# A change to a kernel

A Trainium2 kernel in raw Bass. Each change is traced through the code before it is run; then its result is given, and at the end why.

## The inputs

From the reference program:

~~~python
kernel_name = 'mk_hybrid_d1_jaxref_r8_fc5d6f'
~~~

The reference program's inputs, by name, type and shape:

~~~text
L0_attn_a_x: float32 [1, 2048, 128]
L0_attn_a_adaptive_scale: float32 [16]
L0_attn_a_Wq: float32 [1024, 128]
L0_attn_a_bq: float32 [1024]
L0_attn_a_Wk: float32 [1024, 128]
L0_attn_a_bk: float32 [1024]
L0_attn_a_Wv: float32 [1024, 128]
L0_attn_a_bv: float32 [1024]
L0_attn_a_Wo: float32 [128, 1024]
L0_attn_a_bo: float32 [128]
L0_attn_a_gamma: float32 [128]
L0_attn_a_beta: float32 [128]
L0_attn_b_w_aq: float32 [128, 8, 128]
L0_attn_b_w_ak: float32 [128, 8, 128]
L0_attn_b_w_av: float32 [128, 8, 128]
L0_attn_b_w_ao: float32 [8, 128, 128]
L0_ffn_W1: float32 [128, 512]
L0_ffn_b1: float32 [512]
L0_ffn_W2: float32 [512, 128]
L0_ffn_b2: float32 [128]
~~~

## The kernel

This version passes the check below. Parts that the changes do not touch are left out, as marked.

~~~python
from contextlib import ExitStack
import numpy as np
import concourse.bass as bass
from concourse import mybir
F32 = mybir.dt.float32
F32R = mybir.dt.float32r
F16 = mybir.dt.float16
I32 = mybir.dt.int32
ALU = mybir.AluOpType
ACT = mybir.ActivationFunctionType
X_AXIS = mybir.AxisListType.X
P = 128
T = 2048
D = 128
TILES = T // P
BLK = 512
BLOCKS = T // BLK
BT = BLK // P
# ... lines 19 to 37 left out
HB, DB = 8, 128
# ... lines 39 to 41 left out
ITER_B = HB // 2
UNITS_B = 2 * BLOCKS
# ... lines 44 to 46 left out
SLOTS_B = 4
PR_SLOTS_B = 3
# ... lines 49 to 53 left out
ROW_UNIT = 2.0 ** 15
# ... lines 55 to 61 left out
    hs, qb = divmod(ul, BLOCKS)
# ... lines 63 to 87 left out
    for qb, steps in enumerate(PLAN_B):
        for step, words in enumerate(steps):
# ... lines 90 to 107 left out
    hs, qb = divmod(ul, BLOCKS)
    items = []
    for item in ITEMS_OF_PLAN_B[qb, step]:
# ... lines 111 to 113 left out
        if item[0] in ("turned", "output") and first and ul == 0:
# ... lines 115 to 119 left out
def target_unit(ul, target):
    hs, qb = divmod(ul, BLOCKS)
    return (hs + (target < qb)) * BLOCKS + target
def count_items(items_of, units, steps_of, last=False):
    return sum(len(items_of(ul, s, False, last)) for ul in range(units) for s in range(steps_of(ul)))
# ... lines 125 to 132 left out
ROWS_LEAD_B = 5 * BLOCKS + BT
LEAD_B = ROWS_LEAD_B + 1 + 2 * BT + 1
# ... lines 135 to 138 left out
    for it in range(ITER_A):
        for ul in range(UNITS_A):
# ... lines 141 to 152 left out
PLACES_B = [(it, ul, step) for it in range(ITER_B) for ul in range(UNITS_B) for step in range(steps_b(ul % BLOCKS))]
def number_items_b():
    items_at, rows_of, values_of, n = {}, {0: ROWS_LEAD_B, 1: LEAD_B - 1}, {0: VALUES_AT[BLOCKS - 1]}, LEAD_B
    for g, (it, ul, step) in enumerate(PLACES_B):
        items_at[g] = []
        for item in ring_items_b(ul, step, it == 0, it == ITER_B - 1):
# ... lines 159 to 165 left out
ITEMS_B, ROWS_OF_B, VALUES_OF_B, END_B = number_items_b()
# ... lines 167 to 172 left out
def projects_before(g, delay):
    if g < delay:
        return []
    it, ul, step = PLACES_B[g - delay]
    return [(it * 2 + ul // BLOCKS, n, item[1]) for n, item in ITEMS_B[g - delay] if item[0] == "project"]
def build(nc, x, adaptive_scale, Wq, bq, Wk, bk, Wv, bv, Wo, bo, gamma, beta,
          w_aq, w_ak, w_av, w_ao, W1, b1, W2, b2, rope_cos, rope_sin, out):
    ctx = ExitStack()
    with ctx:
        def sb(name, shape, dt=F32):
            return ctx.enter_context(nc.sbuf_tensor(name, shape, dt))
        def pb(name, shape):
            return ctx.enter_context(nc.psum_tensor(name, shape, F32))
        def sem(name):
            return ctx.enter_context(nc.semaphore(name))
        X = sb("X", [P, TILES, D])
# ... lines 189 to 192 left out
        PBUF = sb("PBUF", [P, 3 * 2 * BLK])
# ... lines 194 to 203 left out
        lifts_b = sb("lifts_b", [P, HB])
# ... lines 205 to 208 left out
        PR = sb("PR", [P, 2, 2 * BLK])
# ... lines 210 to 227 left out
        ATL = sb("ATL", [P, BLK], F16)
# ... lines 229 to 232 left out
        ident = sb("ident", [P, P])
# ... lines 234 to 245 left out
        maxes = sb("maxes", [P, BT, BLOCKS])
        negmax = sb("negmax", [P, BT])
# ... lines 248 to 252 left out
        vexp = sb("vexp", [P, 1])
        vup = sb("vup", [P, 1])
        vdown = sb("vdown", [P, 1])
        KH16, KL16, QH16, QL16 = ([sb(f"{name}16_{i}", [P, T], F16) for i in range(2)]
                                  for name in ("KH", "KL", "QH", "QL"))
# ... lines 258 to 265 stand in the diff
        braw = F[0:HA, 1, 0:P]
        sraw = F[:, 1, P:P + HA]
        WH, WL = (SHARED[:, i * HA * WCOL // 2:(i + 1) * HA * WCOL // 2].bitcast(F16).rearrange(
            "p (h c) -> p h c", c=WCOL) for i in range(2))
        QKB = SHARED[:, HA * WCOL:HA * WCOL + HA]
# ... lines 271 to 273 left out
        XH, XL = XNT[:, 0:T // 2].bitcast(F16), XNT[:, T // 2:T].bitcast(F16)
# ... lines 275 to 280 left out
        PA = PAB[:, 0:half_ab].bitcast(F16).rearrange("p (s q) -> p s q", s=SLOTS_A)
        PB = PAB[:, half_ab:2 * half_ab].bitcast(F16).rearrange("p (s q) -> p s q", s=SLOTS_A)
        VBS = PAB[:, :].bitcast(F16).rearrange("p (a t c) -> p a t c", a=2, c=VB)
# ... lines 284 to 286 left out
        PRB = [PR[:, 0, 0:BLK], PR[:, 0, BLK:2 * BLK], PBUF[:, 4 * BLK:5 * BLK]]
        PAH = PBUF[:, 0:2 * BLK].bitcast(F16).rearrange("p (s q) -> p s q", s=SLOTS_B)
        PAL = PBUF[:, 2 * BLK:4 * BLK].bitcast(F16).rearrange("p (s q) -> p s q", s=SLOTS_B)
# ... lines 290 to 298 left out
        RING = [pb(f"RING{i}", [P, BLK]) for i in range(2)]
# ... lines 300 to 302 left out
        QUARTER = [ST[i // 2][:, (i % 2) * BLK:(i % 2 + 1) * BLK] for i in range(4)]
        SB = [QUARTER[0], QUARTER[1]]
        OB = [(O[0], QUARTER[2]), (O[1], QUARTER[2])]
        TURN_B = [O[0], QUARTER[0], QUARTER[1], O[0]]
        RING3B = [RING[0], RING[1], QUARTER[3]]
# ... lines 308 to 325 left out
        chain = sem("chain")
# ... lines 327 to 371 left out
        def phase(n):
            s = Phase()
            s.ring_put = sem(f"ring_put_{n}")
            s.ring_taken = sem(f"ring_taken_{n}")
            s.rope_summed = sem(f"rope_summed_{n}")
            s.high_ready = sem(f"high_ready_{n}")
            s.operands_ready = sem(f"operands_ready_{n}")
            s.max_ready = sem(f"max_ready_{n}")
# ... lines 380 to 389 stand in the diff
        def move_queries(eng, hs, blk):
            q = slice(blk * BLK, (blk + 1) * BLK)
            high, low = HS[:, blk, :], LS[:, blk, :]
            for dst, src in ((QL16[hs][0:DA, q], high[0:DA, :]), (QL16[hs][DA:P, q], low[0:DA, :]),
# ... lines 394 to 403 left out
        def _(sp):
# ... lines 405 to 422 left out
            sp.wait_ge(sa.ring_taken, 1)
            move_queries(sp, 0, 0)
            for blk in range(1, BLOCKS):
                sp.wait_ge(sa.ring_taken, blk + 1)
# ... lines 427 to 429 left out
            wait(sp, wt_put, 8)
# ... lines 431 to 433 left out
            for g in range(ITER_A * G_A):
                head = g // STEPS_A // BLOCKS
                for n, item in ITEMS_A[g]:
                    if item[0] == "project":
                        sp.wait_ge(sa.ring_taken, n + 1)
                        wait(sp, sa.scores, head * BLOCKS * STEPS_A)
                        move_keys(sp, (head + 1) % 2, item[1], parts_moved)
                        move_queries(sp, (head + 1) % 2, item[1])
            wait(sp, sa.ring_taken, END_A)
# ... lines 443 to 446 left out
            for b in range(BLOCKS):
                wait(sp, x_ready, BLOCKS + b + 1)
                sp.dma_start(oout[:, b * BT:(b + 1) * BT, :], X[:, b * BT:(b + 1) * BT, :]).then_inc(out_done, 16)
            wait(sp, out_done, 16 * BLOCKS)
        @block.gpsimd
        def _(pool):
            tick = [0]
            def link(ins):
                tick[0] += 1
                ins.then_inc(pchain, 1)
                pool.wait_ge(pchain, tick[0])
            link(pool.memset(ident[:, :], 0.0))
            pool.affine_select(out=ident[:, :], in_=ident[:, :], compare_op=ALU.not_equal, fill=1.0, base=0,
                               pattern=[[-1, P]], channel_multiplier=1).then_inc(consts, 1)
            link(pool.memset(mask_raw, 0.0))
            pool.affine_select(out=mask_raw[:, 0, :], in_=mask_raw[:, 0, :], compare_op=ALU.is_ge, fill=MASKED,
                               base=0, pattern=[[-1, P]], channel_multiplier=1)
            pool.affine_select(out=mask_raw[:, 1, :], in_=mask_raw[:, 1, :], compare_op=ALU.is_ge, fill=MASKED,
                               base=0, pattern=[[1, P]], channel_multiplier=-1).then_inc(consts, 1)
# ... lines 466 to 474 stand in the diff
            ins.then_inc(consts, 1)
            pool.memset(VP[:, :, :, 0:V1_AT], 1.0).then_inc(ones_set, 1)
            for i in range(4):
                pool.wait_ge(wh_ready, i + 1)
# ... lines 479 to 483 left out
            pool.tensor_tensor(bv_wide, bv_col[:, :].unsqueeze(2).broadcast_to((P, 8, P)),
                               vup[:, 0:1].unsqueeze(2).broadcast_to((P, 8, P)), ALU.mult).then_inc(bv_ready, 1)
            def p_low(step, g):
                pool.wait_ge(sa.exps, g + 1)
                wait(pool, sa.pv, g - SLOTS_A + 1)
# ... lines 489 to 493 left out
            pool.tensor_tensor(XN[:, :, :], XN[:, :, :], bo_b[:, :].unsqueeze(1).broadcast_to((P, TILES, D)),
                               ALU.add).then_inc(xbo, 1)
            pool.tensor_tensor(X[:, :, :], X[:, :, :], beta_b[:, :].unsqueeze(1).broadcast_to((P, TILES, D)),
                               ALU.add).then_inc(xbo, 1)
# ... lines 498 to 500 left out
            def scale_weights_b(head):
# ... lines 502 to 506 left out
                pool.tensor_tensor(wb_tmp[:, head % 2, 2 * DB:3 * DB], WVB[:, head, :],
                                   b_up[:, at:at + 1].broadcast_to((P, DB)), ALU.mult).then_inc(wb_put, 1)
# ... lines 509 to 522 left out
            def add_b2(r, b):
                pool.wait_ge(xn_ready, (1 + 2 * r) * BLOCKS + b + 1)
                a = X[:, b * BT:(b + 1) * BT, :]
                pool.tensor_tensor(a, a, b2_b[:, :].unsqueeze(1).broadcast_to((P, BT, D)), ALU.add).then_inc(xb2, 1)
# ... lines 527 to 534 left out
            def rope_sum_b(j, item, f, swap):
                pool.wait_ge(sbb.ring_taken, item + 1)
                pool.tensor_tensor(f, f, swap, ALU.add).then_inc(sbb.rope_summed, 1)
# ... lines 538 to 551 left out
            for g, (it, ul, step) in enumerate(PLACES_B):
                c0 = max(0, step - BT * (ul % BLOCKS)) * P
                pool.wait_ge(sbb.exps, g + 1)
                wait(pool, sbb.pv, g - SLOTS_B + 1)
                pool.tensor_tensor(PAL[:, g % SLOTS_B, c0:BLK], PRB[g % PR_SLOTS_B][:, c0:BLK],
                                   PAH[:, g % SLOTS_B, c0:BLK], ALU.subtract).then_inc(p_low_ready_b, 1)
# ... lines 558 to 569 left out
        def _(act):
# ... lines 571 to 575 left out
            def transposed_block(n, bank):
                act.wait_ge(xnt_put, n + 1)
                b = n % BLOCKS
                act.activation(XNT[:, b * BLK:(b + 1) * BLK], bank, ACT.Copy).then_inc(xnt_ready, 1)
# ... lines 580 to 625 left out
            def square_b(i):
# ... lines 627 to 631 left out
                else:
                    act.wait_ge(wt_act, 2)
                    act.activation(wo_squares[:, :], WoT.rearrange("p j c -> p (j c)"), ACT.Square,
                                   scale=float(np.sqrt(D))).then_inc(b_squared, 1)
            for g in range(ITER_A * G_A):
                u, step = divmod(g, STEPS_A)
                wait(act, p_low_ready, g - PR_SLOTS + 1)
                act.wait_ge(sa.scores, g + 1)
                head = u // BLOCKS
                scale = exp_scale[:, head:head + 1]
                act.activation(PRA[g % PR_SLOTS], ST[step % 2][:, :], ACT.Exp, scale=scale)
                wait(act, sa.pv, g - SLOTS_A + 1)
                act.activation(PA[:, step % SLOTS_A, :], ST[step % 2][:, :], ACT.Exp, scale=scale
                               ).then_inc(sa.exps, 1)
                if (u, step) in SQUARES_AT:
                    square_b(SQUARES_AT.index((u, step)))
                if (u, step) == (4, 4):
                    act.wait_ge(b_scaled, 1)
                    act.activation(WOH[:, :, :], WoT, ACT.Copy, scale=b_up[:, OUT_A:OUT_A + 1]).then_inc(wo_high, 1)
            def relu(r, b, j):
                n = (r * BLOCKS + b) * CH + j
                act.wait_ge(hid_put, n + 1)
                wait(act, ffn_put, r * BLOCKS + b - 1)
# ... lines 655 to 659 left out
            def high_weights_b(head):
                act.wait_ge(wb_put, head + 1)
                act.activation(WHB[:, head, :], wb_tmp[:, head % 2, :], ACT.Copy).then_inc(wb_high, 1)
# ... lines 663 to 697 left out
            def high_part_b(hs, j, index, scores_before, f):
                act.wait_ge(sbb.rope_summed, index + 1)
                wait(act, sbb.scores, scores_before)
                q = slice(j // 2 * BLK, (j // 2 + 1) * BLK)
                high = (QH16, KH16)[j % 2]
                act.activation(high[hs][:, q], f, ACT.Copy).then_inc(sbb.high_ready, 1)
            def values_high_b(hs, part, bank, item):
                act.wait_ge(sbb.ring_put, item + 1)
                act.activation(VBS[:, hs, part * BT:(part + 1) * BT, V1B_AT:V2B_AT],
                               bank[:, :].rearrange("p (t c) -> p t c", c=DB), ACT.Copy).then_inc(vb_high, 1)
            def lead_part(j):
                high_part_b(0, j, j, 0, F_LEAD[j % 4])
            def lead_values(part):
                n = VALUES_AT[part]
                values_high_b(0, part, RING3B[n % 3], n)
# ... lines 713 to 733 left out
            for g, (it, ul, step) in enumerate(PLACES_B):
                hs, qb = divmod(ul, BLOCKS)
                head = it * 2 + hs
                c0 = max(0, step - BT * qb) * P
# ... lines 738 to 747 stand in the diff
                if head + 2 < HB and (qb, step) == (2, 10):
                    high_weights_b(head + 2)
                if g == len(PLACES_B) - TILES + 3:
                    for b in range(2):
# ... lines 752 to 755 left out
            def last_block(b):
                act.wait_ge(xnt_put, 3 * BLOCKS + b - 1)
                act.activation(XNT[:, b * BLK:(b + 1) * BLK], O[0][:, :], ACT.Copy).then_inc(xnt_ready, 1)
# ... lines 759 to 766 left out
        def _(dve):
            tick = [0]
            def link(ins):
                ins.then_inc(chain, 1)
                tick[0] += 1
                dve.wait_ge(chain, tick[0])
            def statistics(n, b, src):
                for i in range(BT):
                    ins = dve.bn_stats(stats[:, i, :], src[:, b * BT + i, :])
                link(ins)
# ... lines 777 to 794 left out
            def scale_and_shift(n):
# ... lines 796 to 799 left out
                dve.scalar_tensor_tensor(shift[:, slot, :], meanvar[:, slot, :, 0], -1.0, rstd[:, slot, :],
                                         ALU.mult, ALU.mult).then_inc(shift_ready, 1)
# ... lines 802 to 850 left out
            dve.tensor_reduce(vsum[:, :], PR[:, 0, :], X_AXIS, ALU.add).then_inc(vsum_ready, 1)
            def power_of_two():
# ... lines 853 to 856 left out
                dve.tensor_scalar(vup[:, :].bitcast(I32), vexp[:, :].bitcast(I32), -1.0, float(204 << 23),
                                  ALU.mult, ALU.add).then_inc(vscale_ready, 1)
                dve.tensor_scalar(vdown[:, :].bitcast(I32), vexp[:, :].bitcast(I32), 1.0, float(50 << 23),
                                  ALU.mult, ALU.add).then_inc(vscale_ready, 1)
# ... lines 861 to 865 left out
            for i in range(4):
                dve.wait_ge(wt_put, i + 1)
                dve.tensor_tensor(w_scaled[:, i * 4:i * 4 + 4, :].rearrange("p h (a c) -> p h a c", c=DA),
                                  QUARTER[i].rearrange("p (h a c) -> p h a c", a=2, c=DA),
                                  qk_table[:, i * 4:i * 4 + 4, :].unsqueeze(3).broadcast_to((P, 4, 2, DA)),
                                  ALU.mult).then_inc(wt_dve, 1)
            power_of_two()
            def take_projected_a(head, blk, bank, item):
                dve.wait_ge(sa.ring_put, item + 1)
# ... lines 875 to 878 left out
                link(dve.tensor_scalar(HS[:, blk, :], bank[:, :], bias, None, ALU.add))
                dve.scalar_tensor_tensor(LS[:, blk, :], bank[:, :], bias, HS[:, blk, :],
                                         ALU.add, ALU.subtract).then_inc(sa.ring_taken, 1)
            def take_values_a(hs, half, bank, item):
                dve.wait_ge(sa.ring_put, item + 1)
                vp = VP[:, hs, half * 8:half * 8 + 8, :]
                vf = bank[:, :].rearrange("p (t c) -> p t c", c=DA)
# ... lines 886 to 899 stand in the diff
                               ).then_inc(sa.ring_taken, 1)
                if i == 15:
                    dve.wait_ge(sa.ring_taken, item + 1)
                    dve.tensor_reduce(negmax[:, :], maxes[:, :, :], X_AXIS, ALU.max, negate=True
                                      ).then_inc(sa.max_ready, 1)
                    dve.wait_ge(sa.max_ready, unit + 1)
            def take_rows(s, bank, item, dst, lift):
                dve.wait_ge(s.ring_put, item + 1)
                rows = bank[0:BT, 0:P].unsqueeze(1).broadcast_to((BT, BT, P))
                dve.scalar_tensor_tensor(dst.rearrange("p (a c) -> p a c", c=P), rows, lift, rowmask[:, :, :],
                                         ALU.add, ALU.mult).then_inc(s.ring_taken, 1)
            def take_turned(s, bank, item):
                dve.wait_ge(s.ring_put, item + 1)
                link(dve.tensor_copy(ATH[:, :], bank[:, :]))
                dve.tensor_tensor(ATL[:, :], bank[:, :], ATH[:, :], ALU.subtract).then_inc(s.ring_taken, 1)
            def take_turned_b(bank, item, head):
                dve.wait_ge(sbb.ring_put, item + 1)
                at = 2 * HB + head
                dve.tensor_scalar(AT[:, :], bank[:, :], b_down[:, at:at + 1], None, ALU.mult
                                  ).then_inc(sbb.ring_taken, 1)
            def sum_squares_b(i):
                dve.wait_ge(b_squared, i + 1)
                src = PBUF[:, i * 8 * DB:(i + 1) * 8 * DB].rearrange("p (h c) -> p h c", c=DB)
                dve.tensor_reduce(b_sums[:, i * 8:(i + 1) * 8], src, X_AXIS, ALU.add).then_inc(b_summed, 1)
            def sum_squares_wo():
                dve.wait_ge(b_squared, 4)
                dve.tensor_reduce(b_sums[:, OUT_A:OUT_A + 1], wo_squares[:, :], X_AXIS, ALU.add).then_inc(b_summed, 1)
# ... lines 927 to 930 left out
            def bound_heads_b(bank, item):
                dve.wait_ge(sa.ring_put, item + 1)
                qk = 2 * HB
                dve.tensor_scalar(b_bound[:, 0:qk], bank[:, 0:qk], 4.0, 1e35, ALU.max, ALU.min)
                dve.tensor_scalar(b_bound[:, qk:SCALES_B], bank[:, qk:SCALES_B], 1e-30, 1e35, ALU.max, ALU.min
                                  ).then_inc(sa.ring_taken, 1)
                dve.wait_ge(sa.ring_taken, item + 1)
            def scale_heads_b(part):
# ... lines 939 to 951 left out
                else:
                    up = b_up[:, 0:2 * HB].rearrange("p (h a) -> p h a", a=2)
                    dve.scalar_tensor_tensor(lifts_b[:, :], up[:, :, 0], LIFT_B * DB, up[:, :, 1], ALU.mult,
                                             ALU.mult).then_inc(b_scaled, 1)
            def take_output_a(bank, item, qb):
                dve.wait_ge(sa.ring_put, item + 1)
                a = XN[:, qb * BT:(qb + 1) * BT, :].rearrange("p a c -> p (a c)")
                dve.scalar_tensor_tensor(a, bank[:, :], b_down[:, OUT_A:OUT_A + 1], a, ALU.mult, ALU.add
                                         ).then_inc(sa.ring_taken, 1)
            def take_output(s, bank, item, acc, qb):
                dve.wait_ge(s.ring_put, item + 1)
                a = acc[:, qb * BT:(qb + 1) * BT, :]
                dve.tensor_tensor(a, a, bank[:, :].rearrange("p (a c) -> p a c", c=D),
                                  ALU.add).then_inc(s.ring_taken, 1)
            def normalise_a(ul, units_done):
                hs, qb = divmod(ul, BLOCKS)
                dve.wait_ge(sa.pv, units_done * STEPS_A)
# ... lines 969 to 987 left out
            for c in range(BLOCKS):
# ... lines 989 to 991 left out
                if c == 2:
                    dve.wait_ge(c_in, 64)
                    dve.wait_ge(bo_put, 1)
                    dve.tensor_tensor(bo_b[:, :], bo_b[:, :], QUARTER[2][:, 0:D], ALU.add).then_inc(bo_ready, 1)
# ... lines 996 to 1036 left out
            def settle(*places):
                for i in places:
# ... lines 1039 to 1043 left out
                    else:
                        dve.wait_ge(sa.ring_taken, END_A if b == 3 else END_A - 2)
# ... lines 1046 to 1071 left out
            def take_projected_b(j, bank, item, index):
                dve.wait_ge(sbb.ring_put, item + 1)
                wait(dve, sbb.operands_ready, index - 1)
# ... lines 1075 to 1079 left out
                dve.tensor_tensor(SWAP[half:P, s, :], r[0:half, :], SIN[half:P, q], ALU.mult
                                  ).then_inc(sbb.ring_taken, 1)
            def normalise_b(ul, steps_done):
                dve.wait_ge(sbb.pv, steps_done)
# ... lines 1084 to 1092 left out
            def take_values_b(hs, part, bank, item, count):
                dve.wait_ge(vb_high, count)
                v = VBS[:, hs, part * BT:(part + 1) * BT, :]
                dve.tensor_tensor(v[:, :, V2B_AT:VB], bank[:, :].rearrange("p (t c) -> p t c", c=DB),
                                  v[:, :, V1B_AT:V2B_AT], ALU.subtract).then_inc(sbb.ring_taken, 1)
# ... lines 1098 to 1103 left out
            def take_block_b(b):
                for i in range(2):
                    j, item = 2 * b + i, PROJECT_AT[b] + 2 * i
                    q = slice(b * BLK, (b + 1) * BLK)
                    dve.wait_ge(sbb.ring_put, item + 1)
                    wait(dve, sbb.operands_ready, j - 3)
                    dve.tensor_tensor(F_LEAD[j % 4], RING3B[item % 3][:, :], COS[:, q], ALU.mult
                                      ).then_inc(sbb.ring_taken, 1)
                    dve.wait_ge(sbb.ring_put, item + 2)
                    dve.tensor_tensor(SWAP_LEAD[j % 4], RING3B[(item + 1) % 3][:, :], SIN[:, q], ALU.mult
                                      ).then_inc(sbb.ring_taken, 1)
            def take_lead_values(part):
                n = VALUES_AT[part]
                take_values_b(0, part, RING3B[n % 3], n, part + 1)
# ... lines 1118 to 1129 left out
            take_block_b(2)
            take_lead_values(1)
            take_block_b(3)
            take_lead_values(2)
# ... lines 1134 to 1145 stand in the diff
            def take_settled(b, bank, item):
                dve.wait_ge(sbb.ring_put, item + 1)
                dve.tensor_copy(XNT[:, b * BLK:(b + 1) * BLK], bank[:, :]).then_inc(sbb.ring_taken, 1)
            for g, (it, ul, step) in enumerate(PLACES_B):
                hs, qb = divmod(ul, BLOCKS)
                head = it * 2 + hs
                place = g - (len(PLACES_B) - TILES)
                if place == 1:
                    dve.wait_ge(sbb.ring_taken, output_of_last_head_b(1) + 1)
# ... lines 1155 to 1158 left out
                if step == LAG_B and g > step:
                    normalise_b((ul - 1) % UNITS_B, g - step)
                for n, item in ITEMS_B[g]:
                    bank = RING3B[n % 3]
                    if item[0] == "max":
# ... lines 1164 to 1174 stand in the diff
                        take_values_b(1 - hs, item[1], bank, n, (head + 1) * BLOCKS + item[1] + 1)
                    elif item[0] == "turned":
                        take_turned_b(bank, n, head if qb else head - 1)
                    elif item[0] == "settled":
# ... lines 1179 to 1182 left out
            dve.wait_ge(sbb.ring_taken, n)
            last_ln(2)
            normalise_b(UNITS_B - 1, ITER_B * G_B)
            take_turned_b(RING3B[n % 3], n, HB - 1)
            normalise(4 * BLOCKS + 2, 2)
            take_output(sbb, RING3B[(n + 1) % 3], n + 1, X, BLOCKS - 1)
            dve.wait_ge(sbb.ring_taken, n + 2)
# ... lines 1190 to 1194 left out
        def _(pe):
            def turn_block(n, b, bank):
                for i in range(BT):
                    ins = pe.transpose(bank[:, i * P:(i + 1) * P], XN[:, b * BT + i, :], ident[:, :])
# ... lines 1199 to 1201 left out
            pe.transpose(RING[1][:, 0:HA], braw, ident[0:HA, 0:HA]).then_inc(bias_put, 1)
# ... lines 1203 to 1225 left out
            def claim(s, item):
                wait(pe, s.ring_taken, item - 2)
            def claim_a(item):
                wait(pe, sa.ring_taken, item - RINGS_A + 1)
            def project_a(blk, item, head):
# ... lines 1231 to 1236 left out
                pe.matmul(bank[:, :], WH[:, head, 0:P], XL[:, q], start=False, stop=True).then_inc(sa.ring_put, 1)
            def values_a(half, item, head):
# ... lines 1239 to 1247 left out
                ins.then_inc(sa.ring_put, 1)
            def max_a(unit, i, item):
                head, qb = divmod(unit, BLOCKS)
                if i == 0 and (head > 0 and qb == 0 or unit == 1):
# ... lines 1252 to 1254 left out
                qt, c = divmod(i, BLOCKS)
                at = qb * BLK + qt * P
                pe.matmul(RING3[item % 3][:, :], QL16[head % 2][:, at:at + P], KH16[head % 2][:, c * BLK:(c + 1) * BLK],
                          start=True, stop=True).then_inc(sa.ring_put, 1)
            def rows_a(item, unit):
                claim_a(item)
                pe.wait_ge(sa.max_ready, unit + 1)
                pe.transpose(RING3[item % 3][0:BT, 0:P], negmax[:, :], ident[:, :]).then_inc(sa.ring_put, 1)
            def total_b(item):
                claim_a(item)
# ... lines 1265 to 1274 stand in the diff
                pe.wait_ge(s.o_taken, units_done)
                for i in range(BT):
                    ins = pe.transpose(bank[:, i * P:(i + 1) * P], src[:, i, :], ident[:, :])
                ins.then_inc(s.ring_put, 1)
            def output(s, bank, item, w, turned_item):
                claim(s, item)
                pe.wait_ge(s.ring_taken, turned_item + 1)
                for i in range(BT):
                    ins = pe.matmul(bank[:, i * D:(i + 1) * D], AT[:, i * P:(i + 1) * P], w, start=True, stop=True)
                ins.then_inc(s.ring_put, 1)
# ... lines 1285 to 1295 left out
            for c in range(BLOCKS):
# ... lines 1297 to 1302 left out
                for qt in range(BT):
# ... lines 1304 to 1314 left out
            def pv_a(g, j):
# ... lines 1316 to 1320 left out
                if m == 0:
                    wait(pe, a2_ready, u)
                for qt in range(BT):
# ... lines 1324 to 1327 left out
                    pe.matmul(o[:, V1_AT:V2_AT], high, v[:, V2_AT:VCOL], start=False, stop=False,
                              skip_group_check=True)
                    ins = pe.matmul(o, low, v[:, 0:V2_AT], start=False, stop=(m == TILES - 1),
                                    skip_group_check=True)
                if j == 1:
                    ins.then_inc(sa.pv, 1)
            def output_a(item, turned_item, pair):
                claim_a(item)
                pe.wait_ge(sa.ring_taken, turned_item + 1)
# ... lines 1337 to 1343 left out
                ins.then_inc(sa.ring_put, 1)
            def turned_a(item, qb, units_done):
# ... lines 1346 to 1349 left out
                ins.then_inc(sa.ring_put, 1)
            def scores_a(g):
# ... lines 1352 to 1355 left out
                wait(pe, sa.exps, g - 1)
# ... lines 1357 to 1382 left out
            for g in range(ITER_A * G_A):
# ... lines 1384 to 1399 left out
                if g >= LAG_A:
                    if step == LAG_A and qb == 0:
                        pe.wait_ge(sa.ring_taken, last_values_item(head) + 1)
# ... lines 1403 to 1414 left out
            pe.wait_ge(sa.ring_taken, END_A)
            def hidden_part(r, b, j):
                wait(pe, hid_ready, (r * BLOCKS + b - 1) * CH + j + 1)
# ... lines 1418 to 1423 left out
            def turn_x(n):
                pe.wait_ge(xn_ready, n + 1)
                wait(pe, xnt_ready, n)
                turn_block(n, n % BLOCKS, O[0])
            def ffn_out(r, b):
                wait(pe, x_ready, r * BLOCKS + b)
# ... lines 1430 to 1446 left out
            def project_b(j, bank, item, head):
# ... lines 1448 to 1453 left out
                pe.matmul(bank[:, :], WHB[:, head, w], XL[:, q], start=False, stop=True).then_inc(sbb.ring_put, 1)
            def values_b(part, bank, item, head):
# ... lines 1456 to 1464 left out
                ins.then_inc(sbb.ring_put, 1)
            def max_b(hs, qb, i, c, bank, item, head):
# ... lines 1467 to 1469 left out
                width = BLK if c < qb else (i + 1) * P
# ... lines 1471 to 1473 left out
                pe.matmul(bank[:, 0:width], QH16[hs][:, at:at + P], KH16[hs][:, c * BLK:c * BLK + width],
                          start=(c < qb), stop=True, skip_group_check=True).then_inc(sbb.ring_put, 1)
# ... lines 1476 to 1478 left out
            def project_lead(b):
                pe.wait_ge(xnt_ready, 2 * BLOCKS + b + 1)
                q = slice(b * BLK, (b + 1) * BLK)
                for i in range(2):
                    item = PROJECT_AT[b] + 2 * i
                    project_b(2 * b + i, RING3B[item % 3], item, 0)
                    claim(sbb, item + 1)
                    bank = RING3B[(item + 1) % 3]
# ... lines 1487 to 1489 left out
                    pe.matmul(bank[:, :], high, XL[:, q], start=False, stop=True).then_inc(sbb.ring_put, 1)
            def values_lead(part):
                n = VALUES_AT[part]
                values_b(part, RING3B[n % 3], n, 0)
# ... lines 1494 to 1505 left out
            values_lead(1)
            project_lead(3)
            values_lead(2)
            values_lead(3)
# ... lines 1510 to 1529 stand in the diff
                pe.matmul(tile, KH16[hs][:, keys], QH16[hs][:, q], start=False, stop=False, skip_group_check=True)
                pe.matmul(tile, KL16[hs][:, keys], QH16[hs][:, q], start=False, stop=False, skip_group_check=True)
                pe.matmul(tile, KH16[hs][:, keys], QL16[hs][:, q], start=False, stop=True, skip_group_check=True
                          ).then_inc(sbb.scores, 1)
            def pv_b(g, half):
                it, ul, step = PLACES_B[g]
                hs, qb = divmod(ul, BLOCKS)
                if half == 0:
                    if step == 0:
                        pe.wait_ge(sbb.ring_taken, VALUES_OF_B[it * 2 + hs] + 1)
                        wait(pe, sbb.o_taken, it * UNITS_B + ul - 1)
                    pe.wait_ge(p_low_ready_b, g + 1)
                v = VBS[:, hs, step, :]
                for qt in range(max(2 * half, step - BT * qb), 2 * half + 2):
                    if step == 0 and qt == 3:
                        wait(pe, sbb.fourth_taken, it * UNITS_B + ul)
                    bank, at = (OB[ul % 2][0], qt * V2B_AT) if qt < 3 else (OB[ul % 2][1], 0)
                    o = bank[:, at:at + V2B_AT]
                    tile = slice(qt * P, (qt + 1) * P)
                    high, low = PAH[:, g % SLOTS_B, tile], PAL[:, g % SLOTS_B, tile]
                    pe.matmul(o, high, v[:, 0:V2B_AT], start=(step == 0 and qt in (0, 3)), stop=False,
                              skip_group_check=True)
                    pe.matmul(o[:, V1B_AT:V2B_AT], high, v[:, V2B_AT:VB], start=False, stop=False,
                              skip_group_check=True)
                    ins = pe.matmul(o, low, v[:, 0:V2B_AT], start=False, stop=(step == BT * qb + qt),
                                    skip_group_check=True)
                if half == 1:
                    ins.then_inc(sbb.pv, 1)
            def settled_b(item, b):
                claim(sbb, item)
                pe.wait_ge(xn_ready, 3 * BLOCKS + b + 1)
                for i in range(BT):
                    ins = pe.transpose(RING3B[item % 3][:, i * P:(i + 1) * P], XN[:, b * BT + i, :], ident[:, :])
                ins.then_inc(sbb.ring_put, 1)
            turned_item_b = None
            def ring_item_b(n, item, it, ul):
                nonlocal turned_item_b
                hs, qb = divmod(ul, BLOCKS)
                head = it * 2 + hs
                bank = RING3B[n % 3]
                if item[0] == "max":
                    i, c = max_items_b(item[1])[item[2]]
# ... lines 1572 to 1578 stand in the diff
                    values_b(item[1], bank, n, head + 1)
                elif item[0] == "turned":
                    turned(sbb, bank, n, AB, it * UNITS_B + ul)
                    turned_item_b = n
                elif item[0] == "settled":
                    settled_b(n, item[1])
                else:
                    output(sbb, bank, n, WAO[:, head if qb else head - 1, :], turned_item_b)
            for g, (it, ul, step) in enumerate(PLACES_B):
                if g == 0:
                    scores_b(0)
                    scores_b(1)
# ... lines 1591 to 1597 stand in the diff
                late = sum(item[0] in ("turned", "output") for n, item in items)
                early = items[:len(items) - late]
                for n, item in early[:1]:
                    ring_item_b(n, item, it, ul)
                if g >= LAG_B:
                    pv_b(g - LAG_B, 0)
                for n, item in early[1:2]:
                    ring_item_b(n, item, it, ul)
                if g >= LAG_B:
                    pv_b(g - LAG_B, 1)
                for n, item in early[2:] + items[len(early):]:
                    ring_item_b(n, item, it, ul)
            for g in range(len(PLACES_B) - LAG_B, len(PLACES_B)):
# ... lines 1611 to 1613 left out
            pe.wait_ge(sbb.ring_taken, settled_item_b(1) + 1)
            hidden_part(1, 0, 0)
            turned(sbb, RING3B[n % 3], n, AB, ITER_B * UNITS_B)
            hidden_part(1, 0, 1)
            output(sbb, RING3B[(n + 1) % 3], n + 1, WAO[:, HB - 1, :], n)
            hidden_part(1, 0, 2)
            pe.wait_ge(sbb.ring_taken, n + 2)
# ... lines 1621 to 1624 left out
            for b in range(2, BLOCKS):
                pe.wait_ge(xn_ready, 3 * BLOCKS + b + 1)
                wait(pe, xnt_ready, 3 * BLOCKS + b - 2)
# ... lines 1628 to 1655 left out
~~~

## The check

Each version is built for the chip and then run in the instruction-level simulator with its race detector on. The run must end, and the outputs must be finite and agree with the reference within bounds. A version can fail by a data race, a semaphore race, a deadlock, NaN or inf, wrong values, a read of memory that it has not written, or a refusal by the build. The simulator fills memory that was never written with NaN and refuses most reads of bytes that still belong to an earlier tile. The race detector takes semaphore waits and drains, with what follows from them, as order. Queue order serves between TensorE's matmuls and transposes, except in the row-tile case below; on another engine it does not order a compute instruction's write after an earlier compute instruction's read, whatever the distance. It also counts as data races, when nothing orders them, two engines on one PSUM bank and 32-partition quadrant, reads included; two matmuls from different row tiles of one tiling mode into one bank and quadrant; and two Pool instructions in which different Q7 cores both read or both write the same 16 partitions, the cores being counted from each operand's start partition. A wait on an engine's compute instruction covers its earlier compute instructions. Most reads of SBUF or PSUM bytes last written under another tensor's name are refused, padding included.

## Change 1, to the kernel above

~~~diff
--- before.py
+++ after.py
@@ -258,8 +258,8 @@
         mask_ident = sb("mask_ident", [P, P], F16)
         later_keys = sb("later_keys", [P, P], F16)
         later_keys_t = sb("later_keys_t", [P, P], F16)
-        row_units = sb("row_units", [P, P], F16)
-        MROW = sb("MROW", [P, 2, BLK], F16)
+        negmax16 = sb("negmax16", [P, BLOCKS, BT], F16)
+        SEED = sb("SEED", [P, 2, BLK])
         wqk_raw = RAW[:, 0:HA * P].rearrange("p (h c) -> p h c", c=P)
         wv_raw = RAW[:, HA * P:HA * P + HA * DA].rearrange("p (j c) -> p j c", c=P)
         wo_raw = RAW[:, HA * P + HA * DA:HA * P + 2 * HA * DA].rearrange("p (j c) -> p j c", c=P)
@@ -380,10 +380,17 @@
             s.scores = sem(f"scores_{n}")
             s.exps = sem(f"exps_{n}")
             s.pv = sem(f"pv_{n}")
+            s.seeds = sem(f"seeds_{n}")
+            s.first_exps = sem(f"first_exps_{n}")
             s.fourth_taken = sem(f"fourth_taken_{n}")
             s.o_taken = sem(f"o_taken_{n}")
             return s
         sa, sbb = phase("a"), phase("b")
+        def seed_of(t):
+            it, ul, step = PLACES_B[t]
+            qb = ul % BLOCKS
+            c0 = max(0, step - BT * qb) * P
+            return SB[t % 2][:, c0:BLK], SEED[:, qb % 2, c0:BLK], ROWS_OF_B[it * UNITS_B + ul] + 1
         def wait(eng, s, value):
             if not isinstance(value, int) or value > 0:
                 eng.wait_ge(s, value)
@@ -466,9 +473,6 @@
             link(pool.memset(rowmask[:, :, :], 0.0))
             pool.affine_select(out=rowmask[:, :, :], in_=rowmask[:, :, :], compare_op=ALU.not_equal,
                                fill=1.0 / ROW_UNIT, base=0, pattern=[[-1, BT], [0, P]], channel_multiplier=1).then_inc(consts, 1)
-            pool.memset(MROW[:, :, :], 0.0)
-            link(pool.memset(row_units[:, :], 0.0))
-            pool.memset(row_units[0:BT, :], ROW_UNIT)
             pool.wait_ge(zeros_set, 1)
             for i in range(2):
                 ins = pool.memset(KL16[i][0:BT, :], ROW_UNIT)
@@ -738,10 +742,21 @@
                 scale = exp_scale_b[:, head:head + 1]
                 wait(act, p_low_ready_b, g - PR_SLOTS_B + 1)
                 act.wait_ge(sbb.scores, g + 1)
-                act.activation(PRB[g % PR_SLOTS_B][:, c0:BLK], SB[g % 2][:, c0:BLK], ACT.Exp, scale=scale)
-                wait(act, sbb.pv, g - SLOTS_B + 1)
-                act.activation(PAH[:, g % SLOTS_B, c0:BLK], SB[g % 2][:, c0:BLK], ACT.Exp, scale=scale
-                               ).then_inc(sbb.exps, 1)
+                p = PRB[g % PR_SLOTS_B][:, c0:BLK]
+                if g % 2:
+                    act.activation(p, SB[1][:, c0:BLK], ACT.Exp, scale=scale)
+                    wait(act, sbb.pv, g - SLOTS_B + 1)
+                    act.activation(PAH[:, g % SLOTS_B, c0:BLK], SB[1][:, c0:BLK], ACT.Exp, scale=scale
+                                   ).then_inc(sbb.exps, 1)
+                else:
+                    act.activation(p, SB[0][:, c0:BLK], ACT.Exp, scale=scale).then_inc(sbb.first_exps, 1)
+                    wait(act, sbb.pv, g - SLOTS_B + 1)
+                    act.wait_ge(sbb.first_exps, g // 2 + 1)
+                    act.activation(PAH[:, g % SLOTS_B, c0:BLK], p, ACT.Copy).then_inc(sbb.exps, 1)
+                    if g + 2 < len(PLACES_B):
+                        tile, seed, taken = seed_of(g + 2)
+                        act.wait_ge(sbb.ring_taken, taken)
+                        act.activation(tile, seed, ACT.Copy).then_inc(sbb.seeds, 1)
                 for n, item in ITEMS_B[g]:
                     if item[0] == "values":
                         values_high_b(1 - hs, item[1], RING3B[n % 3], n)
@@ -886,14 +901,19 @@
                 link(dve.tensor_copy(vp[:, :, V1_AT:V2_AT], vf))
                 dve.tensor_tensor(vp[:, :, V2_AT:VCOL], vf, vp[:, :, V1_AT:V2_AT], ALU.subtract
                                   ).then_inc(sa.ring_taken, 1)
-            def take_max(s, bank, item, qt, c, width, chunks, last, unit):
-                dve.wait_ge(s.ring_put, item + 1)
-                dve.reduce_max(maxes[:, qt, c:c + 1], bank[:, 0:width], X_AXIS).then_inc(s.ring_taken, 1)
+            def take_max_b(bank, item, qt, c, width, chunks, last, unit):
+                dve.wait_ge(sbb.ring_put, item + 1)
+                dve.reduce_max(maxes[:, qt, c:c + 1], bank[:, 0:width], X_AXIS).then_inc(sbb.ring_taken, 1)
                 if last:
-                    dve.wait_ge(s.ring_taken, item + 1)
-                    dve.tensor_reduce(negmax[:, :], maxes[:, :, 0:chunks], X_AXIS, ALU.max, negate=True
-                                      ).then_inc(s.max_ready, 1)
-                    dve.wait_ge(s.max_ready, unit + 1)
+                    dve.wait_ge(sbb.ring_taken, item + 1)
+                    head = unit // BLOCKS
+                    link(dve.tensor_reduce(negmax[:, :], maxes[:, :, 0:chunks], X_AXIS, ALU.max, negate=True))
+                    dve.tensor_scalar(negmax16[:, unit % BLOCKS, :], negmax[:, :], lifts_b[:, head:head + 1], 1.0 / ROW_UNIT,
+                                      ALU.add, ALU.mult).then_inc(sbb.max_ready, 1)
+                    dve.wait_ge(sbb.max_ready, unit + 1)
+            def take_seed_b(bank, item, unit):
+                dve.wait_ge(sbb.ring_put, item + 1)
+                dve.tensor_copy(SEED[:, unit % 2, :], bank[:, :]).then_inc(sbb.ring_taken, 1)
             def take_max_a(bank, item, i, unit):
                 dve.wait_ge(sa.ring_put, item + 1)
                 dve.reduce_max(maxes[:, i // BLOCKS, i % BLOCKS:i % BLOCKS + 1], bank[:, :], X_AXIS
@@ -1134,12 +1154,12 @@
             take_lead_values(3)
             for i in range(BT):
                 n = 5 * BLOCKS + i
-                take_max(sbb, RING3B[n % 3], n, i, 0, (i + 1) * P, 1, i == BT - 1, 0)
-            take_rows(sbb, RING3B[ROWS_LEAD_B % 3], ROWS_LEAD_B, MROW[0:BT, 0, :], lifts_b[0:BT, 0:1])
+                take_max_b(RING3B[n % 3], n, i, 0, (i + 1) * P, 1, i == BT - 1, 0)
+            take_seed_b(RING3B[ROWS_LEAD_B % 3], ROWS_LEAD_B, 0)
             for i, (qt, c) in enumerate(max_items_b(1)):
                 n = ROWS_LEAD_B + 1 + i
-                take_max(sbb, RING3B[n % 3], n, qt, c, BLK if c < 1 else (qt + 1) * P, 2, i == 2 * BT - 1, 1)
-            take_rows(sbb, RING3B[(LEAD_B - 1) % 3], LEAD_B - 1, MROW[0:BT, 1, :], lifts_b[0:BT, 0:1])
+                take_max_b(RING3B[n % 3], n, qt, c, BLK if c < 1 else (qt + 1) * P, 2, i == 2 * BT - 1, 1)
+            take_seed_b(RING3B[(LEAD_B - 1) % 3], LEAD_B - 1, 1)
             def last_ln(b):
                 dve.wait_ge(var_ready, 4 * BLOCKS + b)
                 statistics(4 * BLOCKS + b, b, X)
@@ -1164,11 +1184,10 @@
                         target = item[1]
                         todo = max_items_b(target)
                         i, c = todo[item[2]]
-                        take_max(sbb, bank, n, i, c, BLK if c < target else (i + 1) * P, target + 1,
+                        take_max_b(bank, n, i, c, BLK if c < target else (i + 1) * P, target + 1,
                                  item[2] == len(todo) - 1, it * UNITS_B + target_unit(ul, target))
                     elif item[0] == "rows":
-                        h = head + (item[1] < qb)
-                        take_rows(sbb, bank, n, MROW[0:BT, item[1] % 2, :], lifts_b[0:BT, h:h + 1])
+                        take_seed_b(bank, n, item[1])
                     elif item[0] == "project":
                         take_projected_b(item[1], bank, n, (head + 1) * 2 * BLOCKS + item[1])
                     elif item[0] == "values":
@@ -1265,10 +1284,16 @@
                 pe.wait_ge(b_summed, 4)
                 pe.matmul(RING3[item % 3][:, 0:SCALES_B], ones_f[:, :], b_sums[:, :], start=True, stop=True
                           ).then_inc(sa.ring_put, 1)
-            def rows(s, bank, item, unit):
-                claim(s, item)
-                pe.wait_ge(s.max_ready, unit + 1)
-                pe.transpose(bank[0:BT, 0:P], negmax[:, :], ident[:, :]).then_inc(s.ring_put, 1)
+            def spread(bank, qb, first=0):
+                for i in range(first, BT):
+                    ins = pe.matmul(bank[:, i * P:(i + 1) * P],
+                                    negmax16[:, qb, i:i + 1].broadcast_to((P, P)),
+                                    mask_ident[:, :], start=(i == first), stop=True, skip_group_check=True)
+                return ins
+            def seed_b(bank, item, unit):
+                claim(sbb, item)
+                pe.wait_ge(sbb.max_ready, unit + 1)
+                spread(bank, unit % BLOCKS).then_inc(sbb.ring_put, 1)
             def turned(s, bank, item, src, units_done):
                 claim(s, item)
                 pe.wait_ge(s.fourth_taken, units_done)
@@ -1510,20 +1535,20 @@
             for i in range(BT):
                 n = 5 * BLOCKS + i
                 max_b(0, 0, i, 0, RING3B[n % 3], n, 0)
-            rows(sbb, RING3B[ROWS_LEAD_B % 3], ROWS_LEAD_B, 0)
+            seed_b(RING3B[ROWS_LEAD_B % 3], ROWS_LEAD_B, 0)
             pe.wait_ge(ones_set, 2)
             def scores_b(g):
                 it, ul, step = PLACES_B[g]
                 hs, qb = divmod(ul, BLOCKS)
-                if step == 0:
-                    pe.wait_ge(sbb.ring_taken, ROWS_OF_B[it * UNITS_B + ul] + 1)
-                wait(pe, sbb.exps, g - 1)
+                if g % 2 or g == 0:
+                    wait(pe, sbb.exps, g - 1)
+                    spread(SB[g % 2], qb, max(0, step - BT * qb))
+                else:
+                    pe.wait_ge(sbb.seeds, g // 2)
                 keys = slice(step * P, (step + 1) * P)
                 c0 = max(0, step - BT * qb) * P
                 q = slice(qb * BLK + c0, (qb + 1) * BLK)
                 tile = SB[g % 2][:, c0:BLK]
-                pe.matmul(tile, row_units[:, :], MROW[:, qb % 2, c0:BLK], start=True, stop=False,
-                          skip_group_check=True)
                 if step >= BT * qb:
                     pe.matmul(SB[g % 2][:, c0:c0 + P], mask_ident[:, :], later_keys_t[:, :], start=False,
                               stop=False, skip_group_check=True)
@@ -1572,7 +1597,7 @@
                     other = item[1] < qb
                     max_b(1 - hs if other else hs, item[1], i, c, bank, n, head + other)
                 elif item[0] == "rows":
-                    rows(sbb, bank, n, it * UNITS_B + target_unit(ul, item[1]))
+                    seed_b(bank, n, it * UNITS_B + target_unit(ul, item[1]))
                 elif item[0] == "project":
                     project_b(item[1], bank, n, head + 1)
                 elif item[0] == "values":
@@ -1591,7 +1616,7 @@
                     for i, (qt, c) in enumerate(max_items_b(1)):
                         n = ROWS_LEAD_B + 1 + i
                         max_b(0, 1, qt, c, RING3B[n % 3], n, 0)
-                    rows(sbb, RING3B[(LEAD_B - 1) % 3], LEAD_B - 1, 1)
+                    seed_b(RING3B[(LEAD_B - 1) % 3], LEAD_B - 1, 1)
                 elif g > 1:
                     scores_b(g)
                 items = ITEMS_B[g]
~~~

### Trace

1. The hunks in order.
- SBUF: `row_units` and `MROW` go. `negmax16` [128,4,4] fp16 (32 B) and `SEED` [128,2,512] fp32 (4096 B) come.
- `phase`: semaphores `seeds` and `first_exps`, for both phases. `seed_of(t)` names tile, seed slice and ring count.
- Pool: memsets of `MROW` and `row_units` go, one under `link`.
- ACT: odd g as before. Even g computes one Exp, copies `p` to `PAH`, then copies `SEED` into `SB[0]` for g+2.
- DVE: `take_max_b` also writes `negmax16`; `take_seed_b` copies a ring bank to `SEED`. Lead and loop calls are renamed.
- PE: `rows` becomes `spread`/`seed_b`. `scores_b` uses `spread` for odd g and g=0, and a wait on `seeds` for other even g.

2. Space and names. Per partition 256+2048 B leave and 4128 B arrive, a growth of 1824 B. The total cannot be formed from the printed lines. Four semaphores are added, and the total is not printed. `take_rows` is retained.

3. Pool neighbours. The removed `link` incremented its own tick and waited on the same tick, so the remaining links stay consistent. The preceding `affine_select` still increments `consts`, and the removed memsets incremented nothing but `pchain`. Nothing that remains reads the removed buffers.

4. Value of `spread`. `lhsT` is `negmax16[k,qb,i]` repeated over 128 columns, and `rhs` is `mask_ident[k,n]`. Output [m,n] is `negmax16[n]` times the diagonal of `mask_ident`. Before, the seed was fp16 `MROW` times 2^15. The new scaling by `1.0 / ROW_UNIT` needs a diagonal of 2^15; the lines that fill `mask_ident` are left out. Even and odd tiles of a row use the same product (SEED is its fp32 copy), so a row's shift is consistent across steps. Rounding is to fp16 as before. Both operands are fp16, and the stationary step of 0 lies inside the range the Trainium skill's TensorE page gives for fast weight load.

5. Head used for the lift. `unit // BLOCKS` with unit = it·8 + (hs+other)·4 + target gives it·2+hs+other, equal to the old `h = head + (item[1] < qb)`. Lead units 0 and 1 give head 0. This agrees.

6. Written bits in `SB[0]`. At g=0, qb=0, step=0, `spread` issues i=0 with start, which clears the 2 KiB bank, then i=1..3 without start overwrite cleared columns and set bits. All 512 columns have bits set in four quadrants. From g=2, ACT writes the seed and every matmul has `start=False`. The Trainium skill's PSUM page says ACT writes leave the bits alone and that a matmul without `first_mm` accumulates on engine data where the bit is set. Does anything clear the bank later in the loop? The ring uses `RING` and `QUARTER[3]`, outputs use `O` and `QUARTER[2]`, odd tiles use `QUARTER[1]`, so no printed loop line does.

7. Odd tiles. For g=5 (unit 1, step 1), first=0. For a diagonal step 2 of qb=0 (g=2) the seed slice is `c0=256`. For g=3, first=3: one matmul with start on columns 384:512, then scores with the same `c0`. Slices agree.

8. ACT order for even g=2. `scores ≥ 3`; Exp reads `SB[0]` and increments `first_exps` to 2; `act.wait_ge(sbb.first_exps, 2)` makes `p` complete before the Copy reads it. The same wait orders the read of `SB[0]` before the seed write to it. Then `seeds` becomes 2, and PE `scores_b(4)` waits `seeds ≥ 2`. For the last pair, g+2 < len guards the end. Counts match on every trip.

9. Reuse of `p`: ACT's Copy reads slot g%3, and ACT overwrites it at g+3 after `p_low_ready ≥ g+1`. Pool's entry for g follows `exps ≥ g+1`, which the Copy itself increments. Ordered.

10. Odd `SB[1]`: g=3 waits `exps ≥ 2`, so ACT's two reads for g=1 are over. At g=0 and 1 the old wait on `ring_taken` of the lead rows is gone. Earlier readers of `QUARTER[0]` and `[1]`: `TURN_B` reads by ACT precede `xnt_ready`, on which `project_lead` has PE wait for every b.

11. `negmax16` write-read. PE waits `max_ready ≥ unit+1` in `seed_b` before any `spread` of that unit in `scores_b`, and TensorE issues in order. Overwrite: the slot is unit%4, and the new write follows DVE's wait on `ring_put` of max items that PE issues after the old unit's scores, provided a target differs from the running block. `negmax` read then rewritten: `dve.wait_ge(sbb.max_ready, unit + 1)` separates them, and `link` separates reduce from scalar.

12. `SEED` overwrite. Slot qb%2 serves units u and u+2. Could DVE write it while ACT still reads? The old `MROW` had the same parity and was read by PE up to the unit's last scores, so the rows item comes no earlier than that step. Units have 4, 8, 12, 16 steps, so each starts at even g and its last even tile is last−1. PE's `scores_b(last−1)` waited on `seeds` for that tile, after which `seed_b` puts and DVE waits `ring_put`. ACT's read therefore precedes DVE's write.

13. Deadlock question. The wait for a unit's rows moved from PE at its start to ACT at start−2, before ACT's `values` items of that step. If rows came at start−1 with a `values` item at start−2, DVE would wait on `vb_high` for ever. `PLAN_B` is left out. Lead data helps: unit 1's rows are served in the lead, and slot parity forbids rows(1) before unit 3's last step, so rows(1) sits at the preceding head's end, three steps before ACT needs it. Without such a clash PE proceeds: ACT increments `exps` for start−2 before waiting, and `scores_b(start−1)` needs only `exps ≥ start−2`.

14. First trips: ACT at g=0 needs `ROWS_LEAD_B+1`, taken in the lead; at g=2 it needs `LEAD_B`, put by PE at g=0 after scores 0 and 1. DVE takes both before its loop, so neither circles back to ACT.

15. Weighing. No printed line yields a race, a stale read or wrong bits. The riskiest new access is ACT's seed write to `SB[0]` after its own Exp read; `act.wait_ge(sbb.first_exps, g // 2 + 1)` closes it, and `pe.wait_ge(sbb.seeds, g // 2)` closes the PE side. What stays open is the hidden plan (deadlock) and the `mask_ident` scale. A pass is forecast.

Verdict before the run: it passes the check (chance of passing: 77 in 100).

### Result

The version passed the check. It also gave the right result on a Trainium2 chip.

## Why change 1 passed

A near version failed with a data race:

~~~text
RaceCondition: Single-core race (core 0)
WRITE(negmax16) without proper synchronization with prior op READ(negmax16) which is PE instruction #17946, but this WRITE is only synchronized with PE instructions through #17917.
Prior Instruction I-34916 :  PE Matmult wait:S[exps_b]>=38 out=[dt.float32@ST0_set+896:[[1024, 128], [1, 128]]] in=[dt.float16@mask_ident_set:[[128, 128], [1, 128]], dt.float16@negmax16_set+7:[[8, 128], [0, 128]]] start_tensor_calc=True stop_tensor_calc=True tile_size=(128, 128) tile_position=(0, 0) 
[cut]
~~~

From that version to this one:

~~~diff
--- before.py
+++ after.py
@@ -259,5 +259,5 @@
         later_keys = sb("later_keys", [P, P], F16)
         later_keys_t = sb("later_keys_t", [P, P], F16)
-        negmax16 = sb("negmax16", [P, 2, BT], F16)
+        negmax16 = sb("negmax16", [P, BLOCKS, BT], F16)
         SEED = sb("SEED", [P, 2, BLK])
         wqk_raw = RAW[:, 0:HA * P].rearrange("p (h c) -> p h c", c=P)
@@ -909,5 +909,5 @@
                     head = unit // BLOCKS
                     link(dve.tensor_reduce(negmax[:, :], maxes[:, :, 0:chunks], X_AXIS, ALU.max, negate=True))
-                    dve.tensor_scalar(negmax16[:, unit % 2, :], negmax[:, :], lifts_b[:, head:head + 1], 1.0 / ROW_UNIT,
+                    dve.tensor_scalar(negmax16[:, unit % BLOCKS, :], negmax[:, :], lifts_b[:, head:head + 1], 1.0 / ROW_UNIT,
                                       ALU.add, ALU.mult).then_inc(sbb.max_ready, 1)
                     dve.wait_ge(sbb.max_ready, unit + 1)
@@ -1285,8 +1285,8 @@
                 pe.matmul(RING3[item % 3][:, 0:SCALES_B], ones_f[:, :], b_sums[:, :], start=True, stop=True
                           ).then_inc(sa.ring_put, 1)
-            def spread(bank, parity, first=0):
+            def spread(bank, qb, first=0):
                 for i in range(first, BT):
                     ins = pe.matmul(bank[:, i * P:(i + 1) * P],
-                                    negmax16[:, parity, i:i + 1].broadcast_to((P, P)),
+                                    negmax16[:, qb, i:i + 1].broadcast_to((P, P)),
                                     mask_ident[:, :], start=(i == first), stop=True, skip_group_check=True)
                 return ins
@@ -1294,5 +1294,5 @@
                 claim(sbb, item)
                 pe.wait_ge(sbb.max_ready, unit + 1)
-                spread(bank, unit % 2).then_inc(sbb.ring_put, 1)
+                spread(bank, unit % BLOCKS).then_inc(sbb.ring_put, 1)
             def turned(s, bank, item, src, units_done):
                 claim(s, item)
@@ -1543,5 +1543,5 @@
                 if g % 2 or g == 0:
                     wait(pe, sbb.exps, g - 1)
-                    spread(SB[g % 2], qb % 2, max(0, step - BT * qb))
+                    spread(SB[g % 2], qb, max(0, step - BT * qb))
                 else:
                     pe.wait_ge(sbb.seeds, g // 2)
~~~

The easiest break is the lifetime of `negmax16`. Odd steps re-read it through `spread(SB[g % 2], qb, ...)` until a block's last step, while DVE already writes maxima for later units. What keeps it right is one slot per block: `negmax16[:, unit % BLOCKS, :]`.

The near version had two slots. Its message prints the read: offset 7 in rows of 8 is slot 1, column 3; the output at 896 is columns 384:512 of `SB[1]`; `exps_b>=38` means g=39. With 4, 8, 12 and 16 steps per head, that is step 15 of qb 3. The write is not named; likely it is unit 5, target 1 of the next head, whose parity is also 1. PE put its max items before the matmul at g=39, so DVE's waits reached only #17917, short of #17946.

With four slots, units 3 and 5 use slots 3 and 1. Slot 1's earlier user, unit 1, is finished: `(hs + (target < qb)) * BLOCKS + target` gives the next head's target only when the running qb has passed it. PE then issues those max items after the old reads, and DVE waits on `ring_put`.

The rule comes from the message and the check: a write must be ordered after an earlier read on another engine. `SEED` may keep parity slots because its copy waits on the rows item, which `MROW` shared.

The trace in hindsight. The forecast was right. Step 11 decided it: it tied the overwrite of slot unit%4 to max items that PE issues after the old unit's scores. Its proviso rests on the left-out `PLAN_B`; the printed `target_unit` shows only that the next head's unit is named when the running qb has passed the target. It did not test why two slots fail. Step 13's "rows(1) sits at the preceding head's end" rested on the left-out `PLAN_B`, since slot parity gives only the earliest place; step 12's place for the rows items followed from the `MROW` reads of the version that passed; step 4 left the 2^15 diagonal of `mask_ident` open. The pass settles that the run ends, no race is found and the values agree; the chip run also gave the right result.

To carry over. When a consumer that once read a staged copy starts reading the source buffer at every step, recount that buffer's slots against the latest read and the earliest write of the next unit sharing the slot.
